# A change to a kernel

A Trainium2 kernel in raw Bass. Each change is traced through the code before it is run; then its result is given, and at the end why.

## The inputs

From the reference program:

~~~python
kernel_name = 'mk_macaron_d2_jaxref_r4_c97f71'
~~~

The reference program's inputs, by name, type and shape:

~~~text
L0_attn_x: float32 [16, 512, 256]
L0_attn_W_kv: float32 [256, 64]
L0_attn_g_kv: float32 [64]
L0_attn_W_kdec: float32 [64, 256]
L0_attn_W_vdec: float32 [64, 256]
L0_attn_W_q: float32 [256, 128]
L0_attn_W_qdec: float32 [128, 256]
L0_attn_W_krope: float32 [256, 512]
L0_attn_W_qrope: float32 [128, 512]
L0_attn_W_o: float32 [256, 256]
L0_ffn_cn_w1: float32 [256, 256]
L0_ffn_cn_b1: float32 [256]
L0_ffn_cn_w2: float32 [256, 128]
L0_ffn_cn_b2: float32 [128]
L0_ffn_cn_w3: float32 [128, 64]
L0_ffn_cn_b3: float32 [64]
L0_ffn_cn_w4: float32 [64, 1]
L0_ffn_cn_b4: float32 [1]
L0_ffn_gc_w1: float32 [256, 128]
L0_ffn_gc_b1: float32 [128]
L0_ffn_gc_w2: float32 [128, 64]
L0_ffn_gc_b2: float32 [64]
L0_ffn_gc_w3: float32 [64, 1]
L0_ffn_gc_b3: float32 [1]
L0_ffn_adaptive_range: float32 [1]
L1_attn_Wqkv: float32 [256, 768]
L1_attn_bqkv: float32 [768]
L1_attn_Wout: float32 [256, 256]
L1_attn_bout: float32 [256]
L1_attn_gamma: float32 [256]
L1_attn_beta: float32 [256]
L1_attn_W1: float32 [256, 1024]
L1_attn_b1: float32 [1024]
L1_attn_W2: float32 [1024, 256]
L1_attn_b2: float32 [256]
L1_ffn_Win: float32 [256, 64]
L1_ffn_bin_: float32 [64]
L1_ffn_W1: float32 [64, 16]
L1_ffn_b1: float32 [64, 16]
L1_ffn_W2: float32 [64, 16]
L1_ffn_b2: float32 [64]
L1_ffn_Wout: float32 [64, 256]
L1_ffn_bout: float32 [256]
~~~

## The kernel

This version passes the check below. Parts that the changes do not touch are left out, as marked.

~~~python
from contextlib import ExitStack
import numpy as np
import concourse.bass as bass
from concourse import mybir
F32 = mybir.dt.float32
F32R = mybir.dt.float32r
BF16 = mybir.dt.bfloat16
ALU = mybir.AluOpType
ACT = mybir.ActivationFunctionType
AX_X = mybir.AxisListType.X
P = 128
CH = 2
ORDER = {"B": [(c, g) for c in range(2) for g in range(4)],
         "E": [(0, g) for g in (3, 2, 1, 0)] + [(1, g) for g in range(4)]}
CYCLES = 3
HEADS, HD, RD = 16, 16, 32
# ... lines 17 to 21 left out
def attention_shapes(stage, T):
    keys = [T] * HEADS if stage == "B" else [T // s for s in STRIDES]
    tiles = [-(-k // P) for k in keys]
    first = [sum(tiles[:h]) for h in range(HEADS)]
# ... lines 26 to 44 left out
def attention_steps(stage, T):
    order, ropes = ORDER[stage], stage == "B"
# ... lines 47 to 51 left out
    content = [("content", 0, 0), ("content", 0, 1)]
# ... lines 53 to 60 left out
    for n, (c, g) in enumerate(order):
        exps = [(kt, pair) for kt in range(4) for pair in (0, 1) if kt < tiles[4 * g + 2 * pair]]
        extra = {i: [] for i in range(len(exps))}
# ... lines 64 to 66 left out
        if n:
            last = order[n - 1]
            extra[0].append(("sum", *last, max(tiles[4 * last[1]:4 * last[1] + 4]) - 1))
            extra[1].append(("divide", *last))
        if n == 4:
# ... lines 72 to 91 stand in the diff
                extra[at] += ahead[per * i:per * (i + 1)]
        for i, (kt, pair) in enumerate(exps):
            steps += [("exp", c, g, kt, pair)] + extra[i]
    c, g = order[-1]
    return steps + [("sum", c, g, max(tiles[4 * g:4 * g + 4]) - 1), ("divide", c, g), ("att", 1), ("proj", 1)]
def build(nc, ins, out):
    x_in = ins["L0_attn_x"]
    B, T, C = x_in.shape
    TT, KT = T // P, C // P
# ... lines 101 to 104 left out
    _, e_tiles, e_first = attention_shapes("E", T)
    E_SLOTS = sum(e_tiles)
    SCALE = {"B": float(1.0 / np.sqrt(np.float32(HD + RD))), "E": 1.0 / np.sqrt(HD)}
    STEPS = {s: attention_steps(s, T) for s in "BE"}
# ... lines 109 to 114 left out
    with ctx:
# ... lines 116 to 148 left out
        bout_e, gamma_r, beta_r, betab2_r, bout_d = (rows[:, n, :] for n in range(5))
        m_in = sb("m_in", [P, 2, 128])
        m_out = sb("m_out", [P, 256])
        used = [0]
        def col(n=1):
            a = used[0]
            used[0] += n
            return cols[:, a:a + n]
        c_b1, c_b2, c_b3, c_b4 = col(2), col(), col(), col()
        c_g1, c_g2, c_g3 = col(), col(), col()
        c_half4, c_half3 = col(), col()
        c_w4, c_gw3, c_range, c_sign = col(), col(), col(), col()
        c_tf, c_gf, c_base = col(), col(), col()
        c_gkv = col()
# ... lines 163 to 170 stand in the diff
        XT = sb("XT", [P, CH, KT, T])
        stats = sb("stats", [P, CH, TT, 6])
        mv = sb("mv", [P, CH, TT, 2])
        var = sb("var", [P, CH, TT])
        rstd = sb("rstd", [P, CH, TT])
        scratch = sb("scratch", [P, 8192])
        H1 = scratch[:, 0:2048].rearrange("p (c m n) -> p c m n", c=CH, m=2)
        H2 = scratch[:, 2048:3072].rearrange("p (c n) -> p c n", c=CH)
        H3 = scratch[:, 3072:4096].rearrange("p (c n) -> p c n", c=CH)
# ... lines 180 to 186 stand in the diff
        KC = split[:, 2048:4096].rearrange("p (x s n) -> p x s n", x=2, s=2)
        LT = scratch[:, 4096:4864].rearrange("p (m n) -> p m n", m=3)
        AO = scratch[:, 6144:6656]
        NM = scratch[:, 6656:7168]
        ATN = scratch[:, 7168:8192].rearrange("p (t d) -> p t d", t=TT)
        QE = split[:, 0:2048].rearrange("p (x s n) -> p x s n", x=2, s=2)
        KE = split[:, 2048:2048 + 4 * KWIDE].rearrange("p (x s n) -> p x s n", x=2, s=2)
        STACK = sb("STACK", [P, 6, 4, T], F32R)
# ... lines 195 to 197 left out
        E_ROWS = (0, HD, 2 * RD)
        SHIFT = 96
        VB = sb("VB", [P, TT, HEADS, HD + 1])
# ... lines 201 to 206 stand in the diff
        QL, KVT = scratch[:, 4864:5376], scratch[:, 5376:5888]
        HB = scratch[:, 6144:8192].rearrange("p (c t d) -> p c t d", c=CH, t=TT)
        means = sb("means", [P, CH, KT])
        gc_h = sb("gc_h", [P, CH, 4])
        ps = ctx.enter_context(nc.psum_tensor("ps", [P, 8, 512], F32))
        loaded, const_pool, const_dve, const_act = sem("loaded"), sem("const_pool"), sem("const_dve"), sem("const_act")
        cleared = sem("x_loaded")
        x_loaded = cleared
        full = [sem(f"bank_full{b}") for b in range(8)]
        free = [sem(f"bank_free{b}") for b in range(8)]
        class Signal:
            def __init__(self, name, events):
                self.sem, self.events = sem(name), list(events)
            def at(self, *event):
# ... lines 221 to 227 stand in the diff
        cycles = [(s, k, c) for s in "AC" for k in range(CYCLES) for c in seqs]
        coupling_ready = Signal("coupling_ready", cycles)
        moved_pool = Signal("moved_pool", cycles)
        first_moved = Signal("first_moved", cycles)
# ... lines 232 to 238 stand in the diff
        groups = [(s, c, g) for s in "BE" for c, g in ORDER[s]]
        SLOTS = {"B": 2, "E": 4}
        def slot(s, c, g):
            return ORDER[s].index((c, g)) % SLOTS[s]
# ... lines 243 to 248 left out
        shift_in = sem("shift_in")
# ... lines 250 to 252 left out
        def last_exp(s, c, g):
            return [(s, c, "exp", g, *st[3:]) for st in STEPS[s] if st[0] == "exp" and st[1:3] == (c, g)][-1]
        def tile_of(s, c, g, kt):
            return sums.index((s, c, g, kt)) % 2
# ... lines 257 to 263 stand in the diff
        last_sem = x_stored
        V_PARTS = [(st, [h for h in range(HEADS) if STRIDES[h] == st], min(P, T // st)) for st in (1, 2, 4, 8, 16)]
# ... lines 266 to 268 left out
        with nc.Block() as block:
# ... lines 270 to 336 left out
            def _(sp):
                for dst, src in loads:
                    sp.dma_start(dst, src, allow_slow_non_contiguous=True).then_inc(loaded, 16)
                sp.wait_ge(loaded, ALL_LOADS)
# ... lines 341 to 365 left out
            def _(dve):
                n = 0
                def then(ins_):
                    ins_.then_inc(const_dve, 1)
                    nonlocal n
                    n += 1
# ... lines 372 to 383 left out
                dve.wait_ge(const_dve, n)
# ... lines 385 to 397 left out
                for w, turn in ((w_qrope[:], w_qturn[:]), (w_krope[:, 0, :], w_kturn[:, 0, :]),
# ... lines 399 to 401 left out
                    for s in range(2):
                        then(dve.tensor_copy(b[:, :, s, :], a[:, :, 1 - s, :]))
# ... lines 404 to 415 stand in the diff
            eng.wait_ge(full[b], n)
            return ps[:, b, :]
        def read_out(eng, *key):
            b, n = J[key]
            eng.wait_ge(free[b], n)
        def freed(ins_, *key):
            ins_.then_inc(free[J[key][0]], 1)
# ... lines 423 to 426 left out
        def rope_parts(w):
            both = XN[:, "kq".index(w)].rearrange("p (v u) d -> p v (u d)", v=2)
            return both[:, 0, :], both[:, 1, :]
# ... lines 430 to 434 left out
        with nc.Fori(0, TURNS) as turn:
          with nc.Block() as block:
            @block.tensor
            def _(pe):
                count, last_job = [0] * 8, [None] * 8
                def take(bank, *key, width=1):
                    for b in range(bank, bank + width):
                        if last_job[b] is not None and last_job[b] not in [last_job[x] for x in range(bank, b)]:
                            pe.wait_ge(free[last_job[b][0]], last_job[b][1])
                    count[bank] += 1
                    J[key] = (bank, count[bank])
                    for b in range(bank, bank + width):
                        last_job[b] = J[key]
                    return ps[:, bank, :] if width == 1 else ps[:, bank:bank + width, :]
                def mm(dst, lhsT, rhs, start=True, stop=True):
                    return pe.matmul(dst, lhsT, rhs, start=start, stop=stop, skip_group_check=True)
                def transposed(s, c, banks):
                    pe.wait_ge(xn_ready.sem, xn_ready.at(s, c))
                    for f in range(KT):
                        dst = take(banks[f], "xt", s, c, f)
                        for t in range(TT):
                            last = pe.transpose(dst[:, t * P:(t + 1) * P], XN[:, c, t, f * P:(f + 1) * P], ident[:])
                        last.then_inc(full[banks[f]], 1)
                def in_xt(s, c):
                    for f in range(KT):
                        read_out(pe, "xt", s, c, f)
                def product(bank, key, pairs, rows=P, cols_=T):
                    dst = take(bank, *key)
                    for n, (lhsT, rhs) in enumerate(pairs):
                        last = mm(dst[0:rows, 0:cols_], lhsT, rhs, n == 0, n == len(pairs) - 1)
                    last.then_inc(full[bank], 1)
                def coupled(s):
# ... lines 467 to 497 left out
                    for c in seqs:
                        pe.wait_ge(first_moved.sem, first_moved.at(s, CYCLES - 1, c))
                        pe.wait_ge(second_moved.sem, second_moved.at(s, CYCLES - 1, c))
                        for b in range(2):
# ... lines 502 to 505 left out
                            last.then_inc(full[4 * c + 2 + b], 1)
# ... lines 507 to 514 left out
                def latent(c):
# ... lines 516 to 522 left out
                    last.then_inc(full[b], 1)
                    product(side(), ("ql", c), [(w_q[:, f, :], XT[:, c, f, :]) for f in range(KT)])
                def latent_turned(c):
                    pe.wait_ge(xn_ready.sem, xn_ready.at("KV", c))
# ... lines 527 to 530 left out
                    last.then_inc(full[b], 1)
                def content(s, c, x):
# ... lines 533 to 544 left out
                def values(s, c):
                    if s == "B":
                        for n in range(2):
# ... lines 548 to 552 left out
                            last.then_inc(full[b], 1)
# ... lines 554 to 565 left out
                    last.then_inc(full[b], 1)
                def maxima(s, c, g, m):
                    _, _, first = attention_shapes(s, T)
# ... lines 569 to 586 left out
                    last.then_inc(full[b], 1)
                def exponents(s, c, g, kt, pair):
                    keys, _, first = attention_shapes(s, T)
                    r = slot(s, c, g)
                    if (kt, pair) == (0, 0):
                        pe.wait_ge(shift_in, 16 * (groups.index((s, c, g)) + 1))
# ... lines 593 to 607 left out
                    last.then_inc(full[b], 1)
                def add_up(s, c, g, kt):
                    _, tiles, first = attention_shapes(s, T)
# ... lines 611 to 624 left out
                    if kt == depth(s, g) - 1:
                        last.then_inc(full[b], 1)
                    else:
                        last.then_inc(sum_done.sem, 1)
                def turned(b, key, src):
# ... lines 630 to 632 left out
                    last.then_inc(full[b], 1)
                def attention(s):
                    for name, c, *rest in STEPS[s]:
# ... lines 636 to 669 left out
                        elif name == "proj":
# ... lines 671 to 673 left out
                            for n in range(2):
                                b = side()
                                dst = take(b, s, c, "proj", n)
                                for m in range(2):
                                    t = 2 * n + m
                                    for f in range(KT):
# ... lines 680 to 703 stand in the diff
                            t = 2 * b + n
                            for m in range(8):
                                read_out(pe, "up", c, m)
                                last = mm(dst[:, n * C:(n + 1) * C], U[:, m, t * P:(t + 1) * P], w_down[:, m, :],
                                          m == 0, m == 7)
                        last.then_inc(full[6 + b], 1)
                coupled("A")
                for c in seqs:
# ... lines 712 to 724 stand in the diff
                def link(ins_):
                    ins_.then_inc(dve_step, 1)
                    steps[0] += 1
                    dve.wait_ge(dve_step, steps[0])
                def statistics(s, c, src, *after):
                    for key in after:
                        read_out(dve, *key)
                    for t in range(TT):
                        last = dve.bn_stats(stats[:, c, t, :], src[:, t, :])
                    link(last)
                    for t in range(TT):
                        last = dve.bn_aggr(mv[:, c, t, :], stats[:, c, t, :])
                    link(last)
                    dve.tensor_scalar(var[:, c, :], mv[:, c, :, 1], LN_EPS, None, ALU.add).then_inc(var_ready.sem, 1)
                def normalize(s, c, src, dst):
                    dve.wait_ge(rstd_ready.sem, rstd_ready.at(s, c))
                    for t in range(TT):
# ... lines 742 to 754 stand in the diff
                                read_out(dve, "gc", s, 2, c)
                                link(dve.tensor_scalar(gc_h[:, c, 3:4], gc_h[:, c, 2:3], c_gf, c_base, ALU.mult, ALU.add))
                            read_out(dve, "tf", s, k, c)
                            dve.tensor_scalar(TF[:, c, :], TF[:, c, :], c_tf, gc_h[:, c, 3:4],
                                              ALU.mult, ALU.add).then_inc(coupling_ready.sem, 1)
                            dve.wait_ge(coupling_ready.sem, coupling_ready.at(s, k, c))
                            link(dve.tensor_tensor(MV[:, c, 0, :], TF[:, c, :], XT[:, c, 1, :], ALU.mult))
# ... lines 762 to 774 stand in the diff
                    link(dve.tensor_tensor(sq, kv, kv, ALU.mult))
                    link(dve.tensor_reduce(var[:, c, :], sq.rearrange("p (t d) -> p t d", t=TT), AX_X, ALU.add))
                    dve.tensor_scalar(var[:, c, :], var[:, c, :], 1.0 / 64, RMS_EPS, ALU.mult,
                                      ALU.add).then_inc(var_ready.sem, 1)
# ... lines 779 to 782 left out
                    last.then_inc(xn_ready.sem, 1)
                    dve.wait_ge(xn_ready.sem, xn_ready.at("KV", c))
# ... lines 785 to 794 left out
                def rotate(c, g):
# ... lines 796 to 799 left out
                    for w in "kq":
                        a, b = rope_parts(w)
                        src = when_full(dve, "rope", c, g, w, "straight")
                        freed(dve.tensor_tensor(a, src, rope_cos[:], ALU.mult), "rope", c, g, w, "straight")
# ... lines 804 to 820 stand in the diff
                                                   rounded(src[RD * j:RD * j + RD, :]))
                    last.then_inc(placed_dve.sem, 1)
                def row_maxima(s, c, g, m):
                    ts, hs, nk = max_jobs(s, g, T)[m]
                    src = when_full(dve, s, c, "max", g, m)
# ... lines 826 to 842 left out
                def projected(s, c):
                    if s == "E":
                        dve.wait_ge(biased.sem, biased.at("E", c))
                    for b in range(2):
                        src = when_full(dve, s, c, "proj", b).rearrange("p (t d) -> p t d", t=2)
# ... lines 848 to 853 stand in the diff
                            latent(c)
                        elif name == "content":
                            second_parts(s, c, *rest)
                        elif name == "rope":
                            rotate(c, *rest)
                        elif name == "place":
                            place(c, *rest)
                        elif name == "max":
                            row_maxima(s, c, *rest)
                        elif name == "divide":
# ... lines 864 to 919 stand in the diff
                    for f in range(KT):
                        src = when_full(act, "xt", s, c, f)
                        if gc:
                            last = act.activation(XT[:, c, f, :], src, ACT.Copy, accum_out=means[:, c, f:f + 1])
                        elif s == "E2":
                            last = act.activation(XT[:, c, f, :], src, ACT.Identity, scale=c_gamma[:, f:f + 1],
                                                  bias=c_beta[:, f:f + 1])
                        else:
                            last = act.activation(XT[:, c, f, :], src, ACT.Copy)
                        freed(last, "xt", s, c, f)
                def coupled(s):
# ... lines 931 to 971 left out
                def values(s, c):
# ... lines 973 to 979 left out
                    for st, heads, m in V_PARTS:
# ... lines 981 to 983 left out
                        a = src[0:m, at:at + n * t * HD].rearrange("p (t h d) -> p t h d", t=t, d=HD)
                        last = act.activation(dst, a, ACT.Copy)
# ... lines 986 to 992 stand in the diff
                            last = act.activation(SK1[RD * m:RD * m + RD, slot("B", c, g), j, :],
                                                  rounded(rope_parts("k")[1][RD * j:RD * j + RD, :]), ACT.Copy)
                    last.then_inc(placed_act.sem, 1)
                def exponents(s, c, g, kt, pair):
                    when_full(act, s, c, "exp", g, kt, pair)
# ... lines 998 to 1009 left out
                def attention(s):
                    for name, c, *rest in STEPS[s]:
# ... lines 1012 to 1025 left out
                        elif name == "place":
                            place(c, *rest)
                        elif name == "shift":
                            g, = rest
                            src = when_full(act, s, c, "shift", g)
                            n = groups.index((s, c, g))
# ... lines 1032 to 1037 stand in the diff
                            src = when_full(act, s, c, "sum", rest[0])
                            n = groups.index((s, c, rest[0]))
                            if n:
                                e = groups[n - 1]
                                when_full(act, e[0], e[1], "divide", e[2])
                            freed(act.activation(AO, src, ACT.Copy), s, c, "sum", rest[0])
                        elif name == "att":
                            if c:
                                when_full(act, s, c - 1, "proj", 1)
                            for f in range(KT):
                                src = when_full(act, s, c, "att", f)
                                if s == "B":
                                    last = act.activation(ATT[:, f, :], src, ACT.Copy)
# ... lines 1051 to 1078 stand in the diff
                    pool.wait_ge(var_ready.sem, var_ready.at(s, c))
                    pool.tensor_tensor(rstd[:, c, :], var[:, c, :], neg_half[:], ALU.pow).then_inc(rstd_ready.sem, 1)
                def bcast(v):
                    return v.unsqueeze(1).broadcast_to([P, TT, C])
                psteps = [0]
                def link(ins_):
                    ins_.then_inc(pool_step, 1)
                    psteps[0] += 1
                    pool.wait_ge(pool_step, psteps[0])
                def coupled(s):
                    for c in seqs:
                        power(s, c)
                    for k in range(CYCLES):
                        for c in seqs:
                            pool.wait_ge(coupling_ready.sem, coupling_ready.at(s, k, c))
                            pool.tensor_tensor(MV[:, c, 1, :], TF[:, c, :], XT[:, c, 0, :],
                                               ALU.mult).then_inc(moved_pool.sem, 1)
                            pool.wait_ge(moved_pool.sem, moved_pool.at(s, k, c))
# ... lines 1097 to 1108 stand in the diff
                for name, c, *rest in STEPS["B"]:
                    if name == "latent":
# ... lines 1111 to 1129 stand in the diff
                    pool.wait_ge(xn_ready.sem, xn_ready.at("E", c))
# ... lines 1131 to 1153 stand in the diff
                    sp.dma_start(X[:, c], x_v[turn, c]).then_inc(x_loaded, 16)
                def raw(ap):
                    return ap.bitcast(F32)
                def stack(s, c, g):
                    keys, tiles, first = attention_shapes(s, T)
# ... lines 1159 to 1163 left out
                    for j in (0, 2):
# ... lines 1165 to 1181 left out
                        for dst, src in moves:
                            sp.dma_start(raw(dst), src).then_inc(stacked[r], 16)
                for s in "BE":
# ... lines 1185 to 1195 stand in the diff
                    sp.dma_start(o_v[turn, c], X[:, c]).then_inc(x_stored, 16)
                sp.wait_ge(x_stored, 16 * CH)
          nc.all_engine_barrier(sems_to_clear=range(cleared.num, last_sem.num + 1))
# ... lines 1199 to 1213 left out
def kernel(**inputs):
# ... lines 1215 to 1218 left out
    B, T, C = arrays["L0_attn_x"].shape
# ... lines 1220 to 1226 left out
~~~

## The check

Each version is built for the chip and then run in the instruction-level simulator with its race detector on. The run must end, and the outputs must be finite and agree with the reference within bounds. A version can fail by a data race, a semaphore race, a deadlock, NaN or inf, wrong values, a read of memory that it has not written, or a refusal by the build. The simulator fills memory that was never written with NaN and refuses most reads of bytes that still belong to an earlier tile. The race detector takes semaphore waits and drains, with what follows from them, as order. Queue order serves between TensorE's matmuls and transposes, except in the row-tile case below; on another engine it does not order a compute instruction's write after an earlier compute instruction's read, whatever the distance. It also counts as data races, when nothing orders them, two engines on one PSUM bank and 32-partition quadrant, reads included; two matmuls from different row tiles of one tiling mode into one bank and quadrant; and two Pool instructions in which different Q7 cores both read or both write the same 16 partitions, the cores being counted from each operand's start partition. A wait on an engine's compute instruction covers its earlier compute instructions. Most reads of SBUF or PSUM bytes last written under another tensor's name are refused, padding included.

## Change 1, to the kernel above

~~~diff
--- before.py
+++ after.py
@@ -72,20 +72,22 @@
             extra[0].append(("v", 1))
             extra[3].append(("att", 0))
             extra[4].append(("proj", 0))
+        if n == 5 and not ropes:
+            extra[0].append(("norm", 0))
         if ropes and n == 2:
             extra[0].append(("latent", 1))
             extra[3].append(("kvt", 1))
             extra[5].append(("content", 1, 0))
             extra[7].append(("content", 1, 1))
-        if not ropes and n == 3:
-            extra[2].append(("content", 1, 0))
-            extra[3] += [("content", 1, 1)] + [("stack", *order[m]) for m in range(4, 8)]
+        if not ropes and n == 2:
+            extra[0].append(("content", 1, 0))
+            extra[1] += [("content", 1, 1)] + [("stack", *order[m]) for m in range(4, 8)]
         for i in range(1, len(exps)):
             if exps[i][0] != exps[i - 1][0]:
                 extra[i].append(("sum", c, g, exps[i - 1][0]))
         if n + 1 < len(order):
             ahead = maxima(n + 1)
-            first = 3 if ropes and n else 4 if not ropes and n == 3 else 0
+            first = 3 if ropes and n else 2 if not ropes and n == 3 else 0
             where = range(first, len(exps) - 1) if first < len(exps) - 1 else range(first, len(exps))
             per = -(-len(ahead) // len(where))
             for i, at in enumerate(where):
@@ -163,8 +165,8 @@
         c_qkb, c_vb = col(4), col(2)
         c_gamma, c_beta, c_ub = col(2), col(2), col(8)
         c_bin = col()
-        c_mw1, c_mb1, c_mw2, c_mprod = col(8), col(8), col(8), col(8)
-        c_mb2, c_mbias = col(), col()
+        c_mw1, c_mb1, c_mw2 = col(8), col(8), col(8)
+        c_mb2 = col()
         neg_half = sb("neg_half", [P, 4])
         X = sb("X", [P, CH, TT, C])
         XN = sb("XN", [P, CH, TT, C])
@@ -180,7 +182,6 @@
         TF = scratch[:, 4096:5120].rearrange("p (c n) -> p c n", c=CH)
         MV = scratch[:, 5120:7168].rearrange("p (c m n) -> p c m n", c=CH, m=2)
         S = scratch[:, 0:1024].rearrange("p (c n) -> p c n", c=CH)
-        R = scratch[:, 1024:5120].rearrange("p (j n) -> p j n", j=8)
         G = scratch[:, 5120:6144].rearrange("p (c n) -> p c n", c=CH)
         split = scratch
         QC = split[:, 0:2048].rearrange("p (x s n) -> p x s n", x=2, s=2)
@@ -201,6 +202,7 @@
         VE = sb("VE", [P, E_SLOTS, HD + 1])
         PR = sb("PR", [P, 2, 4, T])
         U = PR[:, :, :, :].rearrange("p a j n -> p (a j) n")
+        R = [scratch[:, 1024:5120].rearrange("p (j n) -> p j n", j=8), U]
         MX = sb("MX", [P, TT, P])
         rden = sb("rden", [P, 4, 4])
         ATT = sb("ATT", [P, KT, T])
@@ -221,7 +223,7 @@
                 return self.events.index(event if len(event) > 1 else event[0]) + 1
         seqs = range(CH)
         norms = [(s, c) for s in ("A", "B") for c in seqs] + [("KV", c) for c in seqs] + \
-                [(s, c) for s in ("C", "D", "E", "E2", "E3", "F") for c in seqs]
+                [(s, c) for s in ("C", "D", "E", "E2") for c in seqs] + [(s, c) for c in seqs for s in ("E3", "F")]
         var_ready = Signal("var_ready", norms)
         rstd_ready = Signal("rstd_ready", norms)
         xn_ready = Signal("xn_ready", norms)
@@ -232,7 +234,7 @@
         second_moved = Signal("second_moved", cycles)
         contents = [(s, c, w, x) for s in "BE" for c in seqs for x in range(2) for w in "kq"]
         hi_ready = Signal("hi_ready", contents)
-        ropes = [(*st[1:], w) for st in STEPS["B"] if st[0] == "rope" for w in "kq"]
+        ropes = [st[1:] for st in STEPS["B"] if st[0] == "rope"]
         rope_sum, rope_hi, rope_lo = (Signal(n, ropes) for n in ("rope_sum", "rope_hi", "rope_lo"))
         places = [st[1:] for st in STEPS["B"] if st[0] == "place"]
         placed_act, placed_dve = Signal("placed_act", places), Signal("placed_dve", places)
@@ -257,7 +259,8 @@
         def rounded(ap):
             return ap.bitcast(F32R)
         sum_done = Signal("sum_done", [e for e in sums if e[3] < depth(e[0], e[2]) - 1])
-        biased = Signal("biased", [(s, c) for s in ("D", "E", "HB", "E3", "F") for c in seqs])
+        biased = Signal("biased", [(s, c) for s in ("D", "E", "beta", "HB", "F") for c in seqs])
+        inner_ready = Signal("inner_ready", [(s, c, j) for s in "DF" for c in seqs for j in range(8)])
         g_ready = Signal("g_ready", [(s, c) for s in "DF" for c in seqs])
         dve_step, pool_step = sem("dve_step"), sem("pool_step")
         x_stored = sem("x_stored")
@@ -404,12 +407,6 @@
                 then(dve.tensor_tensor(betab2_r, betab2_r, beta_r, ALU.add))
                 then(dve.tensor_scalar(bout_d, bout_d, 0.5, None, ALU.mult))
                 then(dve.tensor_scalar(m_out[:], m_out[:], 0.5, None, ALU.mult))
-                then(dve.tensor_tensor(c_mprod, c_mw2, c_mb1, ALU.mult))
-                dve.wait_ge(const_dve, n)
-                then(dve.tensor_reduce(c_mbias, c_mprod, AX_X, ALU.add))
-                then(dve.tensor_scalar(c_mb1, c_mb1, -1.0, None, ALU.mult))
-                dve.wait_ge(const_dve, n)
-                then(dve.tensor_tensor(c_mbias, c_mbias, c_mb2, ALU.add))
         J = {}
         def when_full(eng, *key):
             b, n = J[key]
@@ -680,24 +677,24 @@
                                         last = mm(dst[:, m * C:(m + 1) * C], ATT[:, f, t * P:(t + 1) * P], w[:, f, :],
                                                   f == 0, f == KT - 1)
                                 last.then_inc(full[b], 1)
-                def per_feature(s):
-                    for c in seqs:
-                        transposed(s, c, (0, 1))
-                        in_xt(s, c)
-                        product(2 + c, ("s", s, c), [(m_in[:, f, :], XT[:, c, f, :]) for f in range(KT)])
-                    for c in seqs:
-                        pe.wait_ge(g_ready.sem, g_ready.at(s, c))
-                        for b in range(2):
-                            dst = take(4 + 2 * c + b, "mout", s, c, b)
-                            for n in range(2):
-                                t = 2 * b + n
-                                last = mm(dst[:, n * C:(n + 1) * C], G[:, c, t * P:(t + 1) * P], m_out[:])
-                            last.then_inc(full[4 + 2 * c + b], 1)
-                def feed_forward(c):
+                def features_in(s, c):
+                    transposed(s, c, (0, 1))
+                    in_xt(s, c)
+                    product(2 + c, ("s", s, c), [(m_in[:, f, :], XT[:, c, f, :]) for f in range(KT)])
+                def features_out(s, c):
+                    pe.wait_ge(g_ready.sem, g_ready.at(s, c))
+                    for b in range(2):
+                        dst = take(4 + 2 * c + b, "mout", s, c, b)
+                        for n in range(2):
+                            t = 2 * b + n
+                            last = mm(dst[:, n * C:(n + 1) * C], G[:, c, t * P:(t + 1) * P], m_out[:])
+                        last.then_inc(full[4 + 2 * c + b], 1)
+                def up(c):
                     transposed("E2", c, (0, 1))
                     in_xt("E2", c)
                     for m in range(8):
                         product(2 + m % 4, ("up", c, m), [(w_up[:, f, m * P:(m + 1) * P], XT[:, c, f, :]) for f in range(KT)])
+                def down(c):
                     for b in range(2):
                         dst = take(6 + b, "down", c, b)
                         for n in range(2):
@@ -712,13 +709,21 @@
                     transposed("B", c, (0, 1))
                 attention("B")
                 coupled("C")
-                per_feature("D")
+                for c in seqs:
+                    features_in("D", c)
+                for c in seqs:
+                    features_out("D", c)
                 for c in seqs:
                     transposed("E", c, (0, 1))
                 attention("E")
-                for c in seqs:
-                    feed_forward(c)
-                per_feature("F")
+                up(0)
+                down(0)
+                up(1)
+                features_in("F", 0)
+                down(1)
+                features_in("F", 1)
+                for c in seqs:
+                    features_out("F", c)
             @block.vector
             def _(dve):
                 steps = [0]
@@ -742,13 +747,15 @@
                         last = dve.tensor_scalar(dst[:, t, :], src[:, t, :], mv[:, c, t, 0:1], rstd[:, c, t:t + 1],
                                                  ALU.subtract, ALU.mult)
                     last.then_inc(xn_ready.sem, 1)
-                def both_norms(s, after):
+                def both_norms(s, before=None):
                     for c in seqs:
-                        statistics(s, c, X[:, c], *after(c))
+                        if before:
+                            before(c)
+                        if (s, c) != ("C", 0):
+                            statistics(s, c, X[:, c])
                     for c in seqs:
                         normalize(s, c, X[:, c], XN[:, c])
-                def coupled(s, after):
-                    both_norms(s, after)
+                def coupled(s):
                     for k in range(CYCLES):
                         for c in seqs:
                             if k == 0:
@@ -762,13 +769,17 @@
                             dve.wait_ge(moved_pool.sem, moved_pool.at(s, k, c))
                             dve.tensor_tensor(XT[:, c, 0, :], XT[:, c, 0, :], MV[:, c, 0, :],
                                               ALU.add).then_inc(first_moved.sem, 1)
-                    for c in seqs:
+                def came_back(s):
+                    def add(c):
                         for b in range(2):
                             src = when_full(dve, "back", s, c, b)
                             x = X[:, c, 2 * b:2 * b + 2, :]
                             last = dve.scalar_tensor_tensor(x, src.rearrange("p (t d) -> p t d", t=2), 0.5, x,
                                                             ALU.mult, ALU.add)
                             freed(last, "back", s, c, b)
+                        for b in range(2):
+                            read_out(dve, "back", s, c, b)
+                    return add
                 def latent(c):
                     read_out(dve, "kv", c)
                     kv, sq = LT[:, 0, :], LT[:, 1, :]
@@ -804,17 +815,20 @@
                         src = when_full(dve, "rope", c, g, w, "turned")
                         freed(dve.tensor_tensor(b, src, rope_sin[:], ALU.mult), "rope", c, g, w, "turned")
                 def place(c, g):
-                    for w in "kq":
-                        a, b = rope_parts(w)
-                        dve.wait_ge(rope_sum.sem, rope_sum.at(c, g, w))
-                        dve.tensor_copy(rounded(b), a).then_inc(rope_hi.sem, 1)
+                    a, b = rope_parts("k")
+                    dve.wait_ge(rope_sum.sem, rope_sum.at(c, g))
+                    dve.tensor_copy(rounded(b), a).then_inc(rope_hi.sem, 1)
+                    a, b = rope_parts("q")
+                    for part in ("straight", "turned"):
+                        read_out(dve, "rope", c, g, "q", part)
+                    link(dve.tensor_tensor(a, a, b, ALU.add))
+                    link(dve.tensor_copy(rounded(b), a))
+                    link(dve.tensor_tensor(rounded(a), a, b, ALU.subtract))
                     stack_free(dve, "B", c, g)
-                    for w, m in (("q", 1), ("k", 0), ("q", 0)):
+                    for w, m in (("q", 1), ("q", 0), ("k", 0)):
                         src = rope_parts(w)[m]
-                        if m:
-                            dve.wait_ge(rope_hi.sem, rope_hi.at(c, g, w))
-                        else:
-                            dve.wait_ge(rope_lo.sem, rope_lo.at(c, g, w))
+                        if w == "k":
+                            dve.wait_ge(rope_lo.sem, rope_lo.at(c, g))
                         for j in range(4):
                             row = 0 if w == "k" or m else RD
                             last = dve.tensor_copy((SK2 if w == "k" else SQ)[row:row + RD, slot("B", c, g), j, :],
@@ -848,6 +862,10 @@
                         acc = (X if s == "B" else XN)[:, c, 2 * b:2 * b + 2, :]
                         last = dve.tensor_tensor(acc, src, acc, ALU.add)
                         freed(last, s, c, "proj", b)
+                    if s == "E":
+                        statistics("E2", c, XN[:, c], *[(s, c, "proj", b) for b in range(2)])
+                    elif c == 0:
+                        statistics("C", c, X[:, c], *[(s, c, "proj", b) for b in range(2)])
                 def attention(s):
                     for name, c, *rest in STEPS[s]:
                         if name == "latent":
@@ -864,56 +882,63 @@
                             divided(s, c, *rest)
                         elif name == "proj":
                             projected(s, c)
-                def per_feature(s, after):
-                    both_norms(s, after)
-                    for c in seqs:
-                        read_out(dve, "s", s, c)
-                        for j in range(8):
-                            last = dve.tensor_scalar(R[:, j, :], S[:, c, :], c_mw1[:, j:j + 1], c_mb1[:, j:j + 1],
-                                                     ALU.mult, ALU.max)
-                        link(last)
-                        link(dve.tensor_scalar(G[:, c, :], R[:, 0, :], c_mw2[:, 0:1], c_mbias, ALU.mult, ALU.add))
-                        for j in range(1, 8):
-                            last = dve.scalar_tensor_tensor(G[:, c, :], R[:, j, :], c_mw2[:, j:j + 1], G[:, c, :],
-                                                            ALU.mult, ALU.add)
-                            if j < 7:
-                                link(last)
-                        last.then_inc(g_ready.sem, 1)
-                        dve.wait_ge(g_ready.sem, g_ready.at(s, c))
-                    for c in seqs:
+                        elif name == "norm":
+                            normalize("E2", c, XN[:, c], XN[:, c])
+                def inner_sum(s, c):
+                    dve.wait_ge(inner_ready.sem, inner_ready.at(s, c, 0))
+                    link(dve.tensor_scalar(G[:, c, :], R[c][:, 0, :], c_mw2[:, 0:1], c_mb2, ALU.mult, ALU.add))
+                    for j in range(1, 8):
+                        dve.wait_ge(inner_ready.sem, inner_ready.at(s, c, j))
+                        last = dve.scalar_tensor_tensor(G[:, c, :], R[c][:, j, :], c_mw2[:, j:j + 1], G[:, c, :],
+                                                        ALU.mult, ALU.add)
+                        if j < 7:
+                            link(last)
+                    last.then_inc(g_ready.sem, 1)
+                    dve.wait_ge(g_ready.sem, g_ready.at(s, c))
+                def features_added(s):
+                    def add(c):
                         dve.wait_ge(biased.sem, biased.at(s, c))
                         for b in range(2):
                             src = when_full(dve, "mout", s, c, b).rearrange("p (t d) -> p t d", t=2)
                             x = X[:, c, 2 * b:2 * b + 2, :]
-                            last = dve.tensor_tensor(x, src, x, ALU.add)
-                            freed(last, "mout", s, c, b)
-                def outs(name, *rest):
-                    return lambda c: [(name, *rest, c, b) for b in range(2)]
-                dve.wait_ge(x_loaded, 16 * CH)
-                coupled("A", lambda c: [])
-                both_norms("B", outs("back", "A"))
-                attention("B")
-                coupled("C", lambda c: [("B", c, "proj", b) for b in range(2)])
-                per_feature("D", outs("back", "C"))
-                both_norms("E", outs("mout", "D"))
-                attention("E")
-                for c in seqs:
-                    statistics("E2", c, XN[:, c], *[("E", c, "proj", b) for b in range(2)])
-                for c in seqs:
-                    normalize("E2", c, XN[:, c], XN[:, c])
-                for c in seqs:
+                            freed(dve.tensor_tensor(x, src, x, ALU.add), "mout", s, c, b)
+                        for b in range(2):
+                            read_out(dve, "mout", s, c, b)
+                    return add
+                def feed_forward_end(c):
                     dve.wait_ge(biased.sem, biased.at("HB", c))
                     for b in range(2):
                         src = when_full(dve, "down", c, b).rearrange("p (t d) -> p t d", t=2)
                         acc = HB[:, c, 2 * b:2 * b + 2, :]
                         freed(dve.tensor_tensor(acc, src, acc, ALU.add), "down", c, b)
                     statistics("E3", c, HB[:, c], *[("down", c, b) for b in range(2)])
-                for c in seqs:
                     normalize("E3", c, HB[:, c], HB[:, c])
-                for c in seqs:
-                    dve.wait_ge(biased.sem, biased.at("E3", c))
+                    dve.wait_ge(xn_ready.sem, xn_ready.at("E3", c))
+                    link(dve.tensor_tensor(HB[:, c], HB[:, c], gamma_r.unsqueeze(1).broadcast_to([P, TT, C]), ALU.mult))
                     link(dve.tensor_tensor(X[:, c], X[:, c], HB[:, c], ALU.add))
-                per_feature("F", lambda c: [])
+                    statistics("F", c, X[:, c])
+                    normalize("F", c, X[:, c], XN[:, c])
+                dve.wait_ge(x_loaded, 16 * CH)
+                both_norms("A")
+                coupled("A")
+                both_norms("B", came_back("A"))
+                attention("B")
+                both_norms("C", lambda c: [read_out(dve, "B", c, "proj", b) for b in range(2)])
+                coupled("C")
+                both_norms("D", came_back("C"))
+                for c in seqs:
+                    inner_sum("D", c)
+                both_norms("E", features_added("D"))
+                attention("E")
+                normalize("E2", 1, XN[:, 1], XN[:, 1])
+                for c in seqs:
+                    dve.wait_ge(biased.sem, biased.at("beta", c))
+                feed_forward_end(0)
+                inner_sum("F", 0)
+                feed_forward_end(1)
+                inner_sum("F", 1)
+                for c in seqs:
+                    features_added("F")(c)
             @block.scalar
             def _(act):
                 def copied(s, c, gc=False):
@@ -986,7 +1011,7 @@
                         at += n * t * HD
                     freed(last, "v", s, c, 0)
                 def place(c, g):
-                    act.wait_ge(rope_hi.sem, rope_hi.at(c, g, "k"))
+                    act.wait_ge(rope_hi.sem, rope_hi.at(c, g))
                     stack_free(act, "B", c, g)
                     for j in range(4):
                         for m in range(2):
@@ -1032,6 +1057,9 @@
                             if n:
                                 act.wait_ge(shift_in, 16 * n)
                             freed(act.activation(rounded(NM), src, ACT.Copy, scale=-1.0), s, c, "shift", g)
+                            read_out(act, s, c, "shift", g)
+                            act.dma_start(STACK[SHIFT:SHIFT + 1, slot(s, c, g), :, :].bitcast(F32),
+                                          NM[0:P:32, :]).then_inc(shift_in, 16)
                         elif name == "exp":
                             exponents(s, c, *rest)
                         elif name == "sum" and rest[1] == depth(s, rest[0]) - 1:
@@ -1051,28 +1079,42 @@
                                 else:
                                     last = act.activation(ATT[:, f, :], src, ACT.Identity, bias=c_vb[:, f:f + 1])
                                 freed(last, s, c, "att", f)
-                def per_feature(s):
-                    for c in seqs:
-                        copied(s, c)
-                        src = when_full(act, "s", s, c)
-                        freed(act.activation(S[:, c, :], src, ACT.Identity, bias=c_bin), "s", s, c)
-                coupled("A")
-                for c in seqs:
-                    copied("B", c)
-                attention("B")
-                coupled("C")
-                per_feature("D")
-                for c in seqs:
-                    copied("E", c)
-                attention("E")
-                for c in seqs:
+                def features_in(s, c):
+                    copied(s, c)
+                    src = when_full(act, "s", s, c)
+                    freed(act.activation(S[:, c, :], src, ACT.Identity, bias=c_bin), "s", s, c)
+                def inner(s, c):
+                    read_out(act, "s", s, c)
+                    for j in range(8):
+                        act.activation(R[c][:, j, :], S[:, c, :], ACT.Relu, scale=c_mw1[:, j:j + 1],
+                                       bias=c_mb1[:, j:j + 1]).then_inc(inner_ready.sem, 1)
+                def up(c):
                     copied("E2", c)
                     for m in range(8):
                         src = when_full(act, "up", c, m)
                         if c:
                             when_full(act, "down", c - 1, 1)
                         freed(act.activation(U[:, m, :], src, ACT.Relu, bias=c_ub[:, m:m + 1]), "up", c, m)
-                per_feature("F")
+                coupled("A")
+                for c in seqs:
+                    copied("B", c)
+                attention("B")
+                coupled("C")
+                for c in seqs:
+                    features_in("D", c)
+                for c in seqs:
+                    inner("D", c)
+                for c in seqs:
+                    copied("E", c)
+                attention("E")
+                for c in seqs:
+                    up(c)
+                    if c == 0:
+                        continue
+                    features_in("F", 0)
+                    inner("F", 0)
+                features_in("F", 1)
+                inner("F", 1)
             @block.gpsimd
             def _(pool):
                 def power(s, c):
@@ -1097,12 +1139,9 @@
                             pool.wait_ge(first_moved.sem, first_moved.at(s, k, c))
                             pool.tensor_tensor(XT[:, c, 1, :], XT[:, c, 1, :], MV[:, c, 1, :],
                                                ALU.subtract).then_inc(second_moved.sem, 1)
-                def per_feature(s):
-                    for c in seqs:
-                        power(s, c)
-                    for c in seqs:
-                        pool.wait_ge(xn_ready.sem, xn_ready.at(s, c))
-                        pool.tensor_tensor(X[:, c], X[:, c], bcast(bout_d), ALU.add).then_inc(biased.sem, 1)
+                def output_bias(s, c):
+                    pool.wait_ge(xn_ready.sem, xn_ready.at(s, c))
+                    pool.tensor_tensor(X[:, c], X[:, c], bcast(bout_d), ALU.add).then_inc(biased.sem, 1)
                 coupled("A")
                 for c in seqs:
                     power("B", c)
@@ -1111,19 +1150,19 @@
                         power("KV", c)
                     elif name == "rope":
                         g, = rest
-                        for w in "kq":
-                            a, b = rope_parts(w)
-                            for part in ("straight", "turned"):
-                                read_out(pool, "rope", c, g, w, part)
-                            pool.tensor_tensor(a, a, b, ALU.add).then_inc(rope_sum.sem, 1)
+                        a, b = rope_parts("k")
+                        for part in ("straight", "turned"):
+                            read_out(pool, "rope", c, g, "k", part)
+                        pool.tensor_tensor(a, a, b, ALU.add).then_inc(rope_sum.sem, 1)
                     elif name == "place":
-                        g, = rest
-                        for w in "kq":
-                            a, b = rope_parts(w)
-                            pool.wait_ge(rope_hi.sem, rope_hi.at(c, g, w))
-                            pool.tensor_tensor(rounded(a), a, b, ALU.subtract).then_inc(rope_lo.sem, 1)
+                        a, b = rope_parts("k")
+                        pool.wait_ge(rope_hi.sem, rope_hi.at(c, *rest))
+                        pool.tensor_tensor(rounded(a), a, b, ALU.subtract).then_inc(rope_lo.sem, 1)
                 coupled("C")
-                per_feature("D")
+                for c in seqs:
+                    power("D", c)
+                for c in seqs:
+                    output_bias("D", c)
                 for c in seqs:
                     power("E", c)
                 for c in seqs:
@@ -1131,23 +1170,24 @@
                     for f in range(KT):
                         when_full(pool, "xt", "E", c, f)
                     pool.tensor_tensor(XN[:, c], XN[:, c], bcast(bout_e), ALU.add).then_inc(biased.sem, 1)
+                for c in seqs:
+                    pool.tensor_tensor(X[:, c], X[:, c], bcast(beta_r), ALU.add).then_inc(biased.sem, 1)
+                power("E2", 0)
                 when_full(pool, *last_exp("E", *ORDER["E"][-1]))
-                pool.wait_ge(biased.sem, biased.at("E", CH - 1))
+                pool.wait_ge(biased.sem, biased.at("beta", CH - 1))
                 pool.memset(SK1[SHIFT:SHIFT + 1].bitcast(F32), 1.0).then_inc(ones_back, 1)
                 pool.wait_ge(ones_back, 1)
-                for c in seqs:
-                    power("E2", c)
-                for c in seqs:
+                when_full(pool, "E", 1, "att", KT - 1)
+                for c in seqs:
+                    if c:
+                        power("E2", c)
                     pool.wait_ge(xn_ready.sem, xn_ready.at("E2", c))
                     link(pool.tensor_tensor(HB[:, c], XN[:, c], bcast(gamma_r), ALU.mult))
                     pool.tensor_tensor(HB[:, c], HB[:, c], bcast(betab2_r), ALU.add).then_inc(biased.sem, 1)
                 for c in seqs:
                     power("E3", c)
-                for c in seqs:
-                    pool.wait_ge(xn_ready.sem, xn_ready.at("E3", c))
-                    link(pool.tensor_tensor(HB[:, c], HB[:, c], bcast(gamma_r), ALU.mult))
-                    pool.tensor_tensor(HB[:, c], HB[:, c], bcast(beta_r), ALU.add).then_inc(biased.sem, 1)
-                per_feature("F")
+                    power("F", c)
+                    output_bias("F", c)
             @block.sync
             def _(sp):
                 for c in seqs:
@@ -1185,11 +1225,6 @@
                     for name, c, *rest in STEPS[s]:
                         if name == "stack":
                             stack(s, c, *rest)
-                        elif name == "shift":
-                            g, = rest
-                            read_out(sp, s, c, "shift", g)
-                            sp.dma_start(raw(STACK[SHIFT:SHIFT + 1, slot(s, c, g), :, :]),
-                                         NM[0:P:32, :]).then_inc(shift_in, 16)
                 for c in seqs:
                     for b in range(2):
                         read_out(sp, "mout", "F", c, b)
~~~

### Trace

1. Hunks in order.
- `attention_steps`: adds `("norm", 0)` at n == 5 of E; moves `content` and `stack` of sequence 1 from n == 3 to n == 2; `first` becomes 2 at n == 3.
- Columns: `c_mprod` and `c_mbias` go. `R` becomes `[scratch[:, 1024:5120], U]`, where `U` is `PR`.
- Signals: `norms` interleaves E3/F; `ropes` drops w; `biased` gets "beta" and loses "E3"; new `inner_ready`.
- Setup: the negated `c_mb1` and the bias sum go.
- PE: `per_feature` and `feed_forward` are split and reordered.
- DVE: `came_back`, `place`, early statistics for C 0 and E2, `inner_sum`, `feed_forward_end`.
- ACT: the shift DMA, `inner`, reordered tail.
- Pool: k only in rope, `beta_r` into X early, reordered powers.
- SP: the shift DMA goes.

2. Steps of E. Order is (0,3),(0,2),(0,1),(0,0),(1,0)…(1,3). At n == 2 `extra[0]` and `extra[1]` are indexed; `("divide", *last)` already needs `extra[1]` there. Could content of sequence 1 overwrite QE/KE while the maxima of order 3 run in n == 2? In B the maxima of n = 3 run from extra 3 of n = 2, with `("content", 1, 0)` at extra 5, so the same overlap exists. That points to maxima reading STACK, though their operands are left out. The waits of the second parts on earlier stack DMAs are left out too.

3. SP and slots. E has 4 slots, so the stack of order 7 (slot 3) must wait for order 3's exponents. SP can now block from n == 2 until n = 3 has run. If the shift for order 3 sat behind it on SP, that would be a cycle. It has moved: `act.dma_start(STACK[SHIFT:SHIFT + 1, ...` is on ACT. SP then holds only stacks and the stores; no cycle.

4. Shift on ACT. `read_out(act, s, c, "shift", g)` waits for the copy into NM before the DMA reads it. The next copy waits `shift_in, 16 * n`, so one DMA is in flight; PE waits 16·(n+1). For n = 0, 5, 15 the PE values are 16, 96, 256. The Trainium skill's DMA page says only the full 16 means landed, and each wait is for a full multiple. Does row 96 of a reused slot still have readers? The slot's earlier exponents precede the shift matmuls on PE, and ACT waits for the shift bank to be full, which covers them. Both DMA operands are F32, as on SP.

5. Signal order. `var_ready`: C 0 comes in `projected("B", 0)`, at n = 4, after KV 1 (n = 2); then C 1. E2 0 comes at n = 4 of E, E2 1 in the last proj; then E3 0, F 0, E3 1, F 1. This is the list. Pool's powers: E2 0, E2 1, E3 0, F 0, E3 1, F 1. `xn_ready` from DVE has the same order. `biased`: D, E, beta, HB, F, two each, as Pool issues them. `inner_ready`: D 0 gives 1–8, D 1 9–16, F 0 17–24, F 1 25–32, in ACT's order.

6. Norm at n == 5: DVE waits for rstd E2 0. Pool has only E's bias and beta before `power("E2", 0)`, neither of which needs a later DVE step. E2 0's var was written at n = 4. XN[:, 0] was added to in proj and `read_out` in statistics. No cycle, no race.

7. Pool's memset at partition 96. By the check, its core differs from the core that `power("E2", 0)` uses for those partitions, since the operands start at 96 and 0. Pool does not wait on that power itself. Is it ordered? `rstd_ready` E2 0 is waited for by DVE's norm at n = 5; the maxima of order 7 are taken by DVE in n = 6, later; the shift for order 7 derives from them; PE's exponents of order 7 wait for `shift_in`; Pool waits for `last_exp`. The power is covered through that chain. The beta writes are covered by `biased.at("beta", CH - 1)`, and `ones_back` orders what follows.

8. Early beta. X[:, c] is added to after Pool has waited xn_ready E for both sequences, so normalize has read it. DVE touches X next in `feed_forward_end`, after waiting beta. The sum is X + beta + HB·gamma, as before.

9. HB over AO, NM and ATN (6144:8192). Pool waits for `when_full(pool, "E", 1, "att", KT - 1)`; PE's reads of ATN and AO are earlier in its queue, and the NM DMAs are covered by `shift_in`. Closed.

10. Inner layer. The old form max(w·s, −b) needed a bias of Σw2·b + b2; the new form is Relu(w·s + b) with `c_mb2`. `c_mb1` is no longer negated, so they agree. scale and bias are [P, 1] operands, legal on ScalarE. D: R[0] covers TF and H2/H3; ACT reaches it through back → DVE → xn D → PE, after their readers. R[1] is PR, whose B readers are earlier on PE. In F, G ends at 6144, clear of HB; R[0] ends at 5120.

11. R[1] against U in F. `inner("F", 1)` writes U while `down(1)` may read it? PE issues `down(1)` before `features_in("F", 1)`, and ACT waits for that stage's xt and s banks, which covers the down matmuls. U of `up(1)` waits `"down", 0, 1` full.

12. Tail for a cycle. PE: up 0, down 0, up 1, F-in 0, down 1, F-in 1. ACT: up 0, up 1, F-in 0, inner 0, F-in 1, inner 1. DVE: end 0, inner_sum 0, end 1, inner_sum 1. F-in 0 needs xn F 0 from end 0, which needs down 0 and HB 0. inner_sum 0 needs ACT's inner 0, before down 1 is needed. Pool finishes HB 1 from E2 1, normalized before end 0. Banks 6 and 7 for down 1 are freed in end 0. It all advances.

13. DVE dependencies in `feed_forward_end`: `xn_ready.at("E3", c)` is waited before HB·gamma and before mv is rewritten by F; the X add is linked; XN is rewritten after `down` c is full (PE's transposes) and after HB (Pool's read). Pool adds `bout_d` after xn F. Closed.

14. Rope. k goes sum (Pool), hi (DVE), lo (Pool), with (c, g) events on each side. q goes `read_out` of both parts, then three linked DVE steps: a+b, copy to b, a−b. The copies follow. The guard before the next rotate (796–799) is left out; `placed_dve` still falls on the last copy.

15. Weighing. No fault appears in the printed lines. The riskiest access is the memset after the unawaited `power("E2", 0)`, closed by `when_full(pool, *last_exp("E", *ORDER["E"][-1]))` through norm, maxima and shift. The remaining doubt is in the omitted guards of content and rotate. The forecast is a pass.

Verdict before the run: it passes the check (chance of passing: 84 in 100).

### Result

The version passed the check.

## Why change 1 passed

A near version failed with a data race:

~~~text
RaceCondition: Single-core race (core 0)
READ(XN) without proper synchronization with prior op WRITE(XN) which is DVE instruction #123, but this READ is only synchronized with DVE instructions through #122.
Prior Instruction I-3055 : DVE TensorTensor wait:S[bank_full0]>=13 out=[dt.float32@XN_set+1024:[[2048, 128], [1, 512]]] in=[dt.float32@ps_set:[[4096, 128], [1, 512]], dt.float32@rope_cos_set:[[512, 128], [1, 512]]] op=AluOpType.mult  update:S[bank_free0]++1
[cut]
~~~

From that version to this one:

~~~diff
--- before.py
+++ after.py
@@ -820,4 +820,6 @@
                     dve.tensor_copy(rounded(b), a).then_inc(rope_hi.sem, 1)
                     a, b = rope_parts("q")
+                    for part in ("straight", "turned"):
+                        read_out(dve, "rope", c, g, "q", part)
                     link(dve.tensor_tensor(a, a, b, ALU.add))
                     link(dve.tensor_copy(rounded(b), a))
~~~

The easiest place to break is the q half of `place`. Its sum used to run on Pool behind `read_out(pool, "rope", c, g, w, part)`, which protected it in the earlier kernel. The change moves it to DVE, the engine whose two multiplies in `rotate` wrote `a` and `b`. Being on the same queue does not order that read after those writes. The Trainium skill's Vector engine page says the DRAIN does not make a same-engine read-after-write safe, and between DVE instructions the check takes only waits and drains as order.

The lines that keep it right are `for part in ("straight", "turned"):` and `read_out(dve, "rope", c, g, "q", part)`, which wait on the bank counts that the multiplies raise through `freed`.

The near version lacks exactly these two lines. Its message names a DVE multiply by `rope_cos` that writes XN from element 1024 and raises `bank_free0`. That is the straight part of q, since `"kq".index("q")` is 1. The reader is cut; it is likely `link(dve.tensor_tensor(a, a, b, ALU.add))`. It was synchronized only through #122, not #123. With both waits the producers are covered and the linked steps order the rest.

On a chip. No chip run of this version is shown, and a pass in the simulator leaves that open.

The trace in hindsight. The forecast was right. Step 14 holds the deciding access: "q goes `read_out` of both parts". It reports the waits without asking what they prevent, and step 15 ranks the memset as riskiest instead; the run of the near version points to q's sum.

Step 3 is false in "SP then holds only stacks and the stores": SP also begins each turn with `sp.dma_start(X[:, c], x_v[turn, c])`. Those loads come before the stacks, so its finding of no cycle stands.

The semaphore values in step 4 (16, 96, 256), the event orders in step 5 and the ranges in steps 9 and 10 recount correctly. Steps 2 and 14 left doubts on unprinted guards; the pass settles them for the check.

To carry over. When a sum moves from Pool to the DVE that produced its operands, check that the wait on the producers' increments moves with it, because DVE queue order does not cover a read after a write.
